# Expert-ranking reduction moved into the softmax helper, earlier exponentials in the wide expert block, and new filler matmuls on the tensor engine

A Trainium2 kernel in raw Bass, reviewed for correctness before it was run.

## The reference

~~~python
import numpy as np
import jax
import jax.numpy as jnp
def _softmax(x, axis=-1):
    return jax.nn.softmax(x, axis=axis)
def _gelu(x):
    return jax.nn.gelu(x, approximate=True)
def _silu(x):
    return jax.nn.silu(x)
def _sigmoid(x):
    return jax.nn.sigmoid(x)
def _layernorm(x, axis=-1, eps=1e-05):
    m = jnp.mean(x, axis=axis, keepdims=True)
    v = jnp.var(x, axis=axis, keepdims=True)
    return (x - m) / jnp.sqrt(v + eps)
def _scatter_add(tgt, idx, src, axis=0):
    return tgt.at[idx].add(src)
def _segment_sum(src, seg, n):
    return jax.ops.segment_sum(src, seg, n)
kernel_name = 'mk_adaln_d2_jaxref_r8_bf8220'
def setup_inputs(seed: int=0):
    np.random.seed(seed)
    _w = jnp.asarray
    def _L0_attn_setup():
        import jax, jax.numpy as jnp
        import numpy as np
        HIDDEN = 256
        HEADS = 16
        HEAD_DIM = HIDDEN // HEADS
        SCALE = 1.0 / np.sqrt(HEAD_DIM).astype(np.float32)
        key = jax.random.key(seed)
        k1, k2, k3, k4, k5 = jax.random.split(key, 5)
        B, QL = (8, 128)
        NB, BS = (32, 128)
        query = jax.random.normal(k1, (B, QL, HIDDEN), dtype=jnp.float32)
        kv_k = jax.random.normal(k2, (NB, BS, HIDDEN), dtype=jnp.float32)
        kv_v = jax.random.normal(k3, (NB, BS, HIDDEN), dtype=jnp.float32)
        Wq = jax.random.normal(k4, (HIDDEN, HIDDEN), dtype=jnp.float32) * (1.0 / np.sqrt(HIDDEN))
        Wo = jax.random.normal(k5, (HIDDEN, HIDDEN), dtype=jnp.float32) * (1.0 / np.sqrt(HIDDEN))
        return {'query': query, 'kv_k': kv_k, 'kv_v': kv_v, 'Wq': Wq, 'Wo': Wo}
    _L0_attn_in = _L0_attn_setup()
    def _L0_ffn_setup():
        import jax, jax.numpy as jnp
        import numpy as np
        B, S, D, E, FF, TOPK = (4, 256, 256, 8, 64, 2)
        key = jax.random.key(seed)
        k0, k1, k2, k3, k4 = jax.random.split(key, 5)
        x = jax.random.normal(k0, (B, S, D), dtype=jnp.float32)
        router_w = jax.random.normal(k1, (E, D), dtype=jnp.float32) * 0.02
        w1 = jax.random.normal(k2, (E, D, FF), dtype=jnp.float32) * 0.02
        w2 = jax.random.normal(k3, (E, FF, D), dtype=jnp.float32) * 0.02
        w3 = jax.random.normal(k4, (E, D, FF), dtype=jnp.float32) * 0.02
        return {'x': x, 'router_w': router_w, 'w1': w1, 'w2': w2, 'w3': w3}
    _L0_ffn_in = _L0_ffn_setup()
    _L0_c = _w((lambda *s: np.random.randn(*s).astype(np.float32) * 0.05)(1, 256))
    _L0_wmod = _w((lambda *s: np.random.randn(*s).astype(np.float32) * 0.05)(256, 6 * 256) * 256 ** (-0.5))
    def _L1_attn_setup():
        import jax, jax.numpy as jnp
        import numpy as np
        B, SQ, H = (2, 256, 256)
        NH = 16
        HN = H // NH
        key = jax.random.key(seed)
        ks = jax.random.split(key, 6)
        query = jax.random.normal(ks[0], (B, SQ, H), dtype=jnp.float32)
        k_in = jax.random.normal(ks[1], (B, SQ, H), dtype=jnp.float32)
        v_in = jax.random.normal(ks[2], (B, SQ, H), dtype=jnp.float32)
        Wqkv = jax.random.normal(ks[3], (3 * H, H), dtype=jnp.float32) * (1.0 / np.sqrt(H))
        Wproj = jax.random.normal(ks[4], (H, H), dtype=jnp.float32) * (1.0 / np.sqrt(H))
        bproj = jnp.zeros((H,), dtype=jnp.float32)
        return {'query': query, 'key': k_in, 'value': v_in, 'Wqkv': Wqkv, 'Wproj': Wproj, 'bproj': bproj}
    _L1_attn_in = _L1_attn_setup()
    def _L1_ffn_setup():
        import jax, jax.numpy as jnp
        import numpy as np
        B, S, D = (2, 256, 256)
        H, HD = (16, 128)
        E, K, I = (16, 6, 176)
        SI = 352
        EPS = 1e-06
        def rmsnorm(x, w):
            v = jnp.mean(jnp.square(x), axis=-1, keepdims=True)
            return x * jax.lax.rsqrt(v + EPS) * w
        key = jax.random.key(seed)
        ks = jax.random.split(key, 14)
        s = 0.02
        return {'hidden_states': jax.random.normal(ks[0], (B, S, D), jnp.float32), 'ln1_w': jnp.ones((D,), jnp.float32), 'ln2_w': jnp.ones((D,), jnp.float32), 'wq': jax.random.normal(ks[1], (D, H * HD), jnp.float32) * s, 'wk': jax.random.normal(ks[2], (D, H * HD), jnp.float32) * s, 'wv': jax.random.normal(ks[3], (D, H * HD), jnp.float32) * s, 'wo': jax.random.normal(ks[4], (H * HD, D), jnp.float32) * s, 'gate_w': jax.random.normal(ks[5], (E, D), jnp.float32) * s, 'eg_w': jax.random.normal(ks[6], (E, I, D), jnp.float32) * s, 'eu_w': jax.random.normal(ks[7], (E, I, D), jnp.float32) * s, 'ed_w': jax.random.normal(ks[8], (E, D, I), jnp.float32) * s, 'sg_w': jax.random.normal(ks[9], (SI, D), jnp.float32) * s, 'su_w': jax.random.normal(ks[10], (SI, D), jnp.float32) * s, 'sd_w': jax.random.normal(ks[11], (D, SI), jnp.float32) * s}
    _L1_ffn_in = _L1_ffn_setup()
    _L1_c = _w((lambda *s: np.random.randn(*s).astype(np.float32) * 0.05)(1, 256))
    _L1_wmod = _w((lambda *s: np.random.randn(*s).astype(np.float32) * 0.05)(256, 6 * 256) * 256 ** (-0.5))
    _d = {'L0_attn_query': _L0_attn_in['query'], 'L0_attn_kv_k': _L0_attn_in['kv_k'], 'L0_attn_kv_v': _L0_attn_in['kv_v'], 'L0_attn_Wq': _L0_attn_in['Wq'], 'L0_attn_Wo': _L0_attn_in['Wo'], 'L0_ffn_router_w': _L0_ffn_in['router_w'], 'L0_ffn_w1': _L0_ffn_in['w1'], 'L0_ffn_w2': _L0_ffn_in['w2'], 'L0_ffn_w3': _L0_ffn_in['w3'], 'L0_c': _L0_c, 'L0_wmod': _L0_wmod, 'L1_attn_key': _L1_attn_in['key'], 'L1_attn_value': _L1_attn_in['value'], 'L1_attn_Wqkv': _L1_attn_in['Wqkv'], 'L1_attn_Wproj': _L1_attn_in['Wproj'], 'L1_attn_bproj': _L1_attn_in['bproj'], 'L1_ffn_ln1_w': _L1_ffn_in['ln1_w'], 'L1_ffn_ln2_w': _L1_ffn_in['ln2_w'], 'L1_ffn_wq': _L1_ffn_in['wq'], 'L1_ffn_wk': _L1_ffn_in['wk'], 'L1_ffn_wv': _L1_ffn_in['wv'], 'L1_ffn_wo': _L1_ffn_in['wo'], 'L1_ffn_gate_w': _L1_ffn_in['gate_w'], 'L1_ffn_eg_w': _L1_ffn_in['eg_w'], 'L1_ffn_eu_w': _L1_ffn_in['eu_w'], 'L1_ffn_ed_w': _L1_ffn_in['ed_w'], 'L1_ffn_sg_w': _L1_ffn_in['sg_w'], 'L1_ffn_su_w': _L1_ffn_in['su_w'], 'L1_ffn_sd_w': _L1_ffn_in['sd_w'], 'L1_c': _L1_c, 'L1_wmod': _L1_wmod}
    _x0 = _d['L0_attn_query']
    _d['L0_attn_query'] = jax.random.normal(jax.random.fold_in(jax.random.key(seed), 1), (1, 1024, 256), dtype=_x0.dtype)
    del _x0
    return _d
def reference(L0_attn_query, L0_attn_kv_k, L0_attn_kv_v, L0_attn_Wq, L0_attn_Wo, L0_ffn_router_w, L0_ffn_w1, L0_ffn_w2, L0_ffn_w3, L0_c, L0_wmod, L1_attn_key, L1_attn_value, L1_attn_Wqkv, L1_attn_Wproj, L1_attn_bproj, L1_ffn_ln1_w, L1_ffn_ln2_w, L1_ffn_wq, L1_ffn_wk, L1_ffn_wv, L1_ffn_wo, L1_ffn_gate_w, L1_ffn_eg_w, L1_ffn_eu_w, L1_ffn_ed_w, L1_ffn_sg_w, L1_ffn_su_w, L1_ffn_sd_w, L1_c, L1_wmod):
    def _L0_attn_ref(query, kv_k, kv_v, Wq, Wo):
        import jax, jax.numpy as jnp
        import numpy as np
        HIDDEN = 256
        HEADS = 16
        HEAD_DIM = HIDDEN // HEADS
        SCALE = 1.0 / np.sqrt(HEAD_DIM).astype(np.float32)
        B, QL, _ = query.shape
        NB, BS, _ = kv_k.shape
        KV = NB * BS
        Q = (query @ Wq.T).reshape(B, QL, HEADS, HEAD_DIM)
        K = kv_k.reshape(KV, HEADS, HEAD_DIM)
        V = kv_v.reshape(KV, HEADS, HEAD_DIM)
        scores = jnp.einsum('bqhd,khd->bhqk', Q, K) * SCALE
        attn = jax.nn.softmax(scores, axis=-1)
        out = jnp.einsum('bhqk,khd->bqhd', attn, V).reshape(B, QL, HIDDEN)
        return out @ Wo.T
    def _L0_ffn_ref(x, router_w, w1, w2, w3):
        import jax, jax.numpy as jnp
        import numpy as np
        B, S, D, E, FF, TOPK = (4, 256, 256, 8, 64, 2)
        bsz, seq, dim = x.shape
        num_experts = router_w.shape[0]
        x_flat = x.reshape(-1, dim)
        expert_scores = x_flat @ router_w.T
        top_scores, selected = jax.lax.top_k(expert_scores, TOPK)
        top_scores = jax.nn.softmax(top_scores.astype(jnp.float32), axis=-1).astype(x.dtype)
        flat_expert_idx = selected.reshape(-1)
        num_tokens_per_expert = jnp.bincount(flat_expert_idx, length=num_experts)
        sorted_indices = jnp.argsort(flat_expert_idx, stable=True)
        scatter_indices = sorted_indices // TOPK
        x_gathered = x_flat[scatter_indices]
        scores_sorted = top_scores.reshape(-1)[sorted_indices]
        xb = x_gathered.astype(jnp.bfloat16)
        gs = num_tokens_per_expert.astype(jnp.int32)
        w1b = w1.astype(jnp.bfloat16)
        w2b = w2.astype(jnp.bfloat16)
        w3b = w3.astype(jnp.bfloat16)
        x1 = jax.lax.ragged_dot(xb, w1b, gs)
        x3 = jax.lax.ragged_dot(xb, w3b, gs)
        h = jax.nn.silu(x1) * x3
        routed = jax.lax.ragged_dot(h, w2b, gs).astype(x.dtype)
        weighted = routed * scores_sorted[:, None]
        out_flat = jnp.zeros_like(x_flat).at[scatter_indices].add(weighted)
        return out_flat.reshape(bsz, seq, dim)
    def _L1_attn_ref(query, key, value, Wqkv, Wproj, bproj):
        import jax, jax.numpy as jnp
        import numpy as np
        B, SQ, H = (2, 256, 256)
        NH = 16
        HN = H // NH
        b, sq, h = query.shape
        nh, hn = (NH, HN)
        norm = 1.0 / jnp.sqrt(jnp.asarray(hn, query.dtype))
        x = jnp.transpose(query, (1, 0, 2)).reshape(sq * b, h)
        mixed = x @ Wqkv.T
        mixed = mixed.reshape(sq, b, nh, 3, hn)
        q = mixed[..., 0, :]
        k = mixed[..., 1, :]
        v = mixed[..., 2, :]
        q = q.reshape(sq, b * nh, hn).transpose(1, 0, 2)
        k = k.reshape(sq, b * nh, hn).transpose(1, 0, 2)
        v = v.reshape(sq, b * nh, hn).transpose(1, 0, 2)
        attn = jnp.einsum('gqd,gkd->gqk', q, k) * norm
        attn = jax.nn.softmax(attn, axis=-1)
        ctx = jnp.einsum('gqk,gkd->gqd', attn, v)
        ctx = ctx.reshape(nh, b, sq, hn)
        ctx = jnp.transpose(ctx, (2, 1, 0, 3)).reshape(sq * b, h)
        out = ctx @ Wproj.T + bproj
        out = out.reshape(sq, b, h)
        return jnp.transpose(out, (1, 0, 2))
    def _L1_ffn_ref(hidden_states, ln1_w, ln2_w, wq, wk, wv, wo, gate_w, eg_w, eu_w, ed_w, sg_w, su_w, sd_w):
        import jax, jax.numpy as jnp
        import numpy as np
        B, S, D = (2, 256, 256)
        H, HD = (16, 128)
        E, K, I = (16, 6, 176)
        SI = 352
        EPS = 1e-06
        def rmsnorm(x, w):
            v = jnp.mean(jnp.square(x), axis=-1, keepdims=True)
            return x * jax.lax.rsqrt(v + EPS) * w
        b, s, d = hidden_states.shape
        x = hidden_states
        h = rmsnorm(x, ln1_w)
        q = (h @ wq).reshape(b, s, H, HD)
        k = (h @ wk).reshape(b, s, H, HD)
        v = (h @ wv).reshape(b, s, H, HD)
        scores = jnp.einsum('bqhd,bkhd->bhqk', q, k) / np.sqrt(HD).astype(np.float32)
        causal = jnp.tril(jnp.ones((s, s), bool))
        scores = jnp.where(causal, scores, jnp.float32(-1000000000.0))
        attn = jax.nn.softmax(scores, axis=-1)
        ao = jnp.einsum('bhqk,bkhd->bqhd', attn, v).reshape(b, s, H * HD) @ wo
        x = x + ao
        h = rmsnorm(x, ln2_w)
        t = h.reshape(-1, d)
        T = t.shape[0]
        logits = t @ gate_w.T
        probs = jax.nn.softmax(logits, axis=-1)
        topv, topi = jax.lax.top_k(probs, K)
        topv = topv / jnp.sum(topv, axis=-1, keepdims=True)
        cw = jnp.zeros((T, E), t.dtype).at[jnp.arange(T)[:, None], topi].add(topv)
        g = jnp.einsum('td,eid->eti', t, eg_w)
        u = jnp.einsum('td,eid->eti', t, eu_w)
        hh = jax.nn.silu(g) * u
        routed = jnp.einsum('eti,edi,te->td', hh, ed_w, cw)
        shared = jax.nn.silu(t @ sg_w.T) * (t @ su_w.T) @ sd_w.T
        out = x + (routed + shared).reshape(b, s, d)
        return out
    x = L0_attn_query
    mod = (_silu(L0_c) @ L0_wmod).reshape(L0_c.shape[0], 6, 1, -1)
    sa, ca, ga, sb, cb, gb = (mod[:, 0], mod[:, 1], mod[:, 2], mod[:, 3], mod[:, 4], mod[:, 5])
    ga = (2 * (ga >= 0) - 1) * jnp.maximum(jnp.abs(ga), 0.25)
    gb = (2 * (gb >= 0) - 1) * jnp.maximum(jnp.abs(gb), 0.25)
    h = _layernorm(x, axis=-1) * (1 + ca) + sa
    x = x + ga * _L0_attn_ref(h, L0_attn_kv_k, L0_attn_kv_v, L0_attn_Wq, L0_attn_Wo)
    h = _layernorm(x, axis=-1) * (1 + cb) + sb
    x = x + gb * _L0_ffn_ref(h, L0_ffn_router_w, L0_ffn_w1, L0_ffn_w2, L0_ffn_w3)
    mod = (_silu(L1_c) @ L1_wmod).reshape(L1_c.shape[0], 6, 1, -1)
    sa, ca, ga, sb, cb, gb = (mod[:, 0], mod[:, 1], mod[:, 2], mod[:, 3], mod[:, 4], mod[:, 5])
    ga = (2 * (ga >= 0) - 1) * jnp.maximum(jnp.abs(ga), 0.25)
    gb = (2 * (gb >= 0) - 1) * jnp.maximum(jnp.abs(gb), 0.25)
    h = _layernorm(x, axis=-1) * (1 + ca) + sa
    x = x + ga * _L1_attn_ref(h, L1_attn_key, L1_attn_value, L1_attn_Wqkv, L1_attn_Wproj, L1_attn_bproj)
    h = _layernorm(x, axis=-1) * (1 + cb) + sb
    x = x + gb * _L1_ffn_ref(h, L1_ffn_ln1_w, L1_ffn_ln2_w, L1_ffn_wq, L1_ffn_wk, L1_ffn_wv, L1_ffn_wo, L1_ffn_gate_w, L1_ffn_eg_w, L1_ffn_eu_w, L1_ffn_ed_w, L1_ffn_sg_w, L1_ffn_su_w, L1_ffn_sd_w)
    return x
_drawn_inputs = setup_inputs
def setup_inputs(seed=0):
    import zlib
    import numpy as np
    out = dict(_drawn_inputs(seed))
    spreads = {'L1_attn_bproj': (0.0, 1.699), 'L1_ffn_ln1_w': (1.0, 0.6), 'L1_ffn_ln2_w': (1.0, 0.6)}
    factors = {'L0_attn_kv_k': 8.0,
     'L0_attn_kv_v': 8.0,
     'L0_attn_Wq': 8.0,
     'L0_attn_Wo': 8.0,
     'L0_ffn_router_w': 8.0,
     'L0_ffn_w1': 8.0,
     'L0_ffn_w2': 8.0,
     'L0_ffn_w3': 8.0,
     'L0_c': 7.41,
     'L0_wmod': 7.815,
     'L1_attn_Wqkv': 2.789,
     'L1_attn_Wproj': 2.75,
     'L1_ffn_wq': 8.0,
     'L1_ffn_wk': 8.0,
     'L1_ffn_wv': 8.0,
     'L1_ffn_wo': 8.0,
     'L1_ffn_gate_w': 8.0,
     'L1_ffn_eg_w': 8.0,
     'L1_ffn_eu_w': 8.0,
     'L1_ffn_ed_w': 8.0,
     'L1_ffn_sg_w': 8.0,
     'L1_ffn_su_w': 8.0,
     'L1_ffn_sd_w': 8.0}
    for name, (base, spread) in spreads.items():
        noise = np.random.default_rng([zlib.crc32(name.encode()), seed]).standard_normal(out[name].shape)
        drawn = base * np.exp(spread * noise) if base else spread * noise
        out[name] = jnp.asarray(drawn.astype(out[name].dtype))
    for name, factor in factors.items():
        out[name] = (out[name] * factor).astype(out[name].dtype)
    return out
~~~

## The kernel before

This version passed the check below.

Parts that the change does not touch are left out, as marked.

~~~python
from contextlib import ExitStack
import numpy as np
import concourse.bass as bass
from concourse import mybir
F32 = mybir.dt.float32
BF16 = mybir.dt.bfloat16
F32R = mybir.dt.float32r
ALU = mybir.AluOpType
ACT = mybir.ActivationFunctionType
AX = mybir.AxisListType
P = 128
T = 1024
TT = T // P
D = 256
DC = D // P
H = 16
HD = 16
QH = 512
STRIP = 64
MROWS = 3
FIRST_ROW, LOW_K = 16, 32
TURN_ROWS = STRIP + MROWS
class Room:
# ... lines 24 to 26 left out
    def end(self):
        for s in self.cleared:
            self.nc.release_semaphore(s)
        numbers = [s.num for s in self.sems]
        self.nc.clear_and_free_semaphores(self.sems)
        self.cleared[:] = [self.nc.alloc_semaphore(name=f"{self.tag}_held{n}", num=n) for n in numbers]
    def sb(self, name, shape, dt=F32):
        return self.ctx.enter_context(self.nc.sbuf_tensor(f"{self.tag}_{name}", shape, dt))
    def sem(self, name):
        self.sems.append(self.nc.alloc_semaphore(name=f"{self.tag}_{name}"))
# ... lines 37 to 39 left out
CLEARED = []
# ... lines 41 to 47 left out
DIRECT = (H - 2, H - 1)
class Merge:
    PARTS = ((0, 8, 0), (8, DIRECT[0], 1))
    PIECES = ((0, 8), (8, 12), (12, DIRECT[0]))
    STEPS = 20
    PAIRS = 12
# ... lines 54 to 168 left out
    def select(self, dve):
        by_strip = self.ident[:, :].rearrange("p (g r) -> p r g", r=32)
        for n in range(2):
            dve.tensor_reduce(self.w_direct[:, n, D:D + 1], by_strip[:, HD:HD + 1, :], AX.X, ALU.add).then_inc(self.sel_ready, 1)
    def reciprocals(self, dve, n):
        rows = self.den_rows(n)
# ... lines 175 to 228 left out
class Attention:
# ... lines 230 to 388 left out
    def make_pick(self, dve):
# ... lines 390 to 393 left out
        for first in (FIRST_ROW, LOW_K):
            dve.tensor_copy(high[:, :, first:first + HD], one.broadcast_to([HD, 2, HD])).then_inc(self.pick_ready, 1)
        dve.tensor_copy(low[:, :, LOW_K + HD:STRIP], one.broadcast_to([HD, 2, HD])).then_inc(self.pick_ready, 1)
    def prepare(self, block):
        @block.gpsimd
# ... lines 399 to 403 left out
    def run(self, block, load_q, load_kr, q_loads, merge, projection, stats, front=None, weights=None, low_weights=None):
# ... lines 405 to 751 left out
        def _(dve):
            def first_pass_chunk(n):
# ... lines 754 to 763 left out
                dve.tensor_reduce(self.max_part[:, u % 2, qt, ch:ch + 1],
                                  psum[:, 2 * (n % 2):2 * (n % 2) + 2, :], AX.XY, ALU.max).then_inc(self.s1_free, 1)
                if c == steps - 1:
                    dve.wait_ge(self.s1_free, n + 1)
# ... lines 768 to 815 left out
        def _(act):
# ... lines 817 to 828 left out
            def load_table():
                act.wait_ge(self.zeros_ready, 1)
                act.activation(self.one[:, :], self.zeros[:, 0:1], ACT.Exp).then_inc(self.table_loaded, 1)
            def put_first_queries(half, bank):
                act.wait_ge(self.q_set, 1)
# ... lines 834 to 843 left out
            else:
# ... lines 845 to 854 left out
                projection.values(act)
            act.wait_ge(self.table_loaded, 1)
            put_row(0)
            for u in range(us):
                for j in range(nkt):
# ... lines 860 to 867 left out
                    act.activation(self.probs[:, p % self.pring, :], psum[:, self.bank_of(self.filling(j)), :],
                                   ACT.Exp).then_inc(self.exp_done, 1)
            if self.long:
                take_sums(us - 1)
            act.activation(self.one[:, :], self.zeros[:, 0:1], ACT.Sqrt).then_inc(self.table_loaded, 1)
            act.wait_ge(self.table_loaded, 2)
LN_EPS = 1e-5
RMS_EPS = 1e-6
class LowWeights:
    def __init__(self, nc, ctx, router_dram, gate_dram, up_dram, down_dram):
        def sb(name, shape, dt=F32):
            return ctx.enter_context(nc.sbuf_tensor(f"low_{name}", shape, dt))
# ... lines 880 to 912 left out
class Front:
    COL_BANK = 6
    ROWS = ((6, 0, 2, 5), (7, 0, 5, 5), (8, 0, 3, 7), (9, 0, 4, 7), (11, 1, 0, 6), (12, 1, 1, 6), (13, 1, 2, 4), (14, 1, 5, 4), (16, 1, 3, 7), (17, 1, 4, 7))
# ... lines 916 to 947 left out
    def register(self, block, attention, c_dram, wmod_dram, ident_dram, x_dram, extra_dram, extra, wq_dram):
# ... lines 949 to 995 left out
        def _(dve):
            done = [0]
            def step(ins, n=1):
                done[0] += n
                ins.then_inc(self.steps, 1)
                dve.wait_ge(self.steps, done[0])
            dve.memset(self.ones_bf[:, :], 1.0).then_inc(self.ones_ready, 1)
            dve.memset(self.ones[:, :], 1.0).then_inc(self.ones_ready, 1)
            dve.wait_ge(self.exp_ready, 1)
            dve.tensor_scalar(self.c_exp[:, :], self.c_exp[:, :], 1.0, None, ALU.add).then_inc(self.silu_steps, 1)
            dve.wait_ge(self.silu_steps, 1)
# ... lines 1007 to 1037 left out
        def _(act):
            act.wait_ge(self.c_loaded, 16)
            act.activation(self.c_exp[:, :], self.c[:, :], ACT.Exp, scale=-1.0).then_inc(self.exp_ready, 1)
            act.wait_ge(self.exp_ready, 1)
            act.wait_ge(self.ones_ready, 2)
            act.activation(self.root[:, :], self.ones[:, 0:1], ACT.Sqrt).then_inc(self.root_table, 1)
# ... lines 1044 to 1129 left out
def load_all(eng, loads, loaded):
    for dst, src in loads:
        eng.dma_start(dst, src).then_inc(loaded, 16)
    if loads:
        eng.wait_ge(loaded, 16 * len(loads))
def keep_busy(pe, psum, ident_bf, n, bank=7):
    for _ in range(n):
        pe.matmul(psum[:, bank, 0:P], ident_bf[:, :], ident_bf[:, :], start=True, stop=True)
# ... lines 1138 to 1283 left out
            dve.wait_ge(self.high_done, n + 1)
            dve.scalar_tensor_tensor(self.lows[i][:, c, cut], self.psum[:, 4 + n % 4, :], 0.25 if i == 0 else 1.0, self.highs[i][:, c, cut],
                                     ALU.mult, ALU.subtract).then_inc(self.low_done, 1)
def rank_experts(dve, scores, n_exp, s, above, rank, best, e, steps, done, less_ready):
    def step(ins):
        done[0] += 1
        ins.then_inc(steps, 1)
        dve.wait_ge(steps, done[0])
    step(dve.tensor_copy(s[:, :, :].rearrange("p t e -> p (t e)"), scores))
    step(dve.tensor_reduce(best[:, :], s[:, :, :], AX.X, ALU.max))
    dve.tensor_tensor(e[:, :, :], s[:, :, :], best[:, :].unsqueeze(2).broadcast_to([P, TT, n_exp]),
                      ALU.subtract).then_inc(less_ready, 1)
    for e_at in range(n_exp):
        for lo, hi, op in ((0, e_at, ALU.is_ge), (e_at, n_exp, ALU.is_gt)):
            if lo < hi:
                dve.tensor_tensor(above[:, :, e_at, lo:hi], s[:, :, lo:hi], s[:, :, e_at:e_at + 1].broadcast_to([P, TT, hi - lo]),
                                  op).then_inc(steps, 1)
                done[0] += 1
    dve.wait_ge(steps, done[0])
    step(dve.tensor_reduce(rank[:, :, :], above[:, :, :, :], AX.X, ALU.add))
def best_softmax(dve, n_exp, top, rank, e, total, steps, done, exp_ready, cw_ready):
    def step(ins):
        done[0] += 1
        ins.then_inc(steps, 1)
        dve.wait_ge(steps, done[0])
    step(dve.tensor_scalar(rank[:, :, :], rank[:, :, :], float(top), None, ALU.is_lt))
    dve.wait_ge(exp_ready, 1)
    step(dve.tensor_tensor(e[:, :, :], e[:, :, :], rank[:, :, :], ALU.mult))
    step(dve.tensor_reduce(total[:, :], e[:, :, :], AX.X, ALU.add))
    step(dve.reciprocal(total[:, :], total[:, :]))
    dve.tensor_tensor(e[:, :, :], e[:, :, :], total[:, :].unsqueeze(2).broadcast_to([P, TT, n_exp]),
                      ALU.mult).then_inc(cw_ready, 1)
def experts_low(nc, psum, h_t, h_bf, scale_col, bias_col, weights, ident, ident_bf, gate, x, stats):
    ff, hid, n_exp, top = 64, 512, 8, 2
    mt = hid // P
    with ExitStack() as ctx:
        normal = Normal(Room(nc, ctx, "n1", CLEARED))
        r = Room(nc, ctx, "low", CLEARED)
        s = r.sb("s", [P, TT, n_exp])
        above = r.sb("above", [P, TT, n_exp, n_exp])
        rank = r.sb("rank", [P, TT, n_exp])
        best = r.sb("best", [P, TT])
        e = r.sb("e", [P, TT, n_exp])
        total = r.sb("total", [P, TT])
        one = r.sb("one", [P, 2])
        w_router, w_bf, w2 = weights.router, weights.up, weights.down
        x1 = r.sb("x1", [P, 2, hid], BF16)
# ... lines 1331 to 1335 left out
        add = r.sb("add", [P, 2, 2 * D])
        s_full, steps, less_ready, exp_ready, cw_ready, one_set, table_loaded = (
            r.sem(n) for n in ("s_full", "steps", "less_ready", "exp_ready", "cw_ready", "one_set", "table_loaded"))
        full, x1_done, x3_done, silu_done = (r.sem(n) for n in ("full", "x1_done", "x3_done", "silu_done"))
        hid_done, hw_done, turned, hid_hi, hid_lo = (r.sem(n) for n in ("hid_done", "hw_done", "turned", "hid_hi", "hid_lo"))
# ... lines 1341 to 1350 left out
        def _(pe):
# ... lines 1352 to 1378 left out
            for t in range(TT):
                if t % 4 == 0:
                    normal.half_ready(pe, t // 4)
                for k in range(DC):
                    mm = pe.matmul(psum[:, 0, t * n_exp:(t + 1) * n_exp], h_t[:, k, t * P:(t + 1) * P], w_router[:, k, :],
                                   start=(k == 0), stop=(k == DC - 1))
            mm.then_inc(s_full, 1)
            up(0)
            up(1)
            keep_busy(pe, psum, ident_bf, 50)
            for t in range(TT + 1):
                if t < TT:
# ... lines 1391 to 1396 left out
        def _(act):
# ... lines 1398 to 1412 left out
            act.wait_ge(one_set, 1)
            act.activation(one[:, 1:2], one[:, 0:1], ACT.Exp).then_inc(table_loaded, 1)
            act.wait_ge(less_ready, 1)
            act.activation(e[:, :, :], e[:, :, :], ACT.Exp).then_inc(exp_ready, 1)
            take_hidden(0)
            silu(0)
            take_hidden(1)
            silu(1)
            for t in range(TT):
                high(t)
                if t + 2 < TT:
                    take_hidden(t + 2)
                    silu(t + 2)
            act.activation(one[:, 1:2], one[:, 0:1], ACT.Sqrt).then_inc(table_loaded, 1)
            act.wait_ge(table_loaded, 2)
        @block.vector
        def _(dve):
            def weigh(t):
# ... lines 1431 to 1436 left out
                dve.tensor_tensor(hid_w[:, t % 2, :].rearrange("p (e f) -> p e f", f=ff), hid_bf[:, t % 2, :].rearrange("p (e f) -> p e f", f=ff),
                                  e[:, t, :].unsqueeze(2).broadcast_to([P, n_exp, ff]), ALU.mult).then_inc(hw_done, 1)
            def low(t):
                dve.wait_ge(hid_hi, t + 1)
# ... lines 1441 to 1445 left out
                    dve.wait_ge(x_done, i - 1)
                dve.tensor_tensor(add[:, i % 2, :].rearrange("p (a n) -> p a n", n=D),
                                  psum[:, y_bank(i), :].rearrange("p (a n) -> p a n", n=D),
                                  gate.unsqueeze(1).broadcast_to([P, 2, D]), ALU.mult).then_inc(add_done, 1)
                dve.wait_ge(add_done, i + 1)
                dve.tensor_tensor(x[:, 2 * i:2 * i + 2, :], x[:, 2 * i:2 * i + 2, :],
                                  add[:, i % 2, :].rearrange("p (a n) -> p a n", n=D), ALU.add).then_inc(x_done, 1)
            def statistics(i):
                dve.wait_ge(x_done, i + 1)
                for t in (2 * i, 2 * i + 1):
                    dve.bn_stats(stats[:, t, :], x[:, t, :]).then_inc(stats_done, 1)
            dve.memset(one[:, 0:1], 0.0).then_inc(one_set, 1)
            for i in range(2):
                normal.half_ready(dve, i)
                dve.tensor_copy(h_bf[:, :, i * 512:(i + 1) * 512], h_t[:, :, i * 512:(i + 1) * 512]).then_inc(cast, 1)
            dve.wait_ge(s_full, 1)
            done = [0]
            rank_experts(dve, psum[:, 0, 0:TT * n_exp], n_exp, s, above, rank, best, e, steps, done, less_ready)
            best_softmax(dve, n_exp, top, rank, e, total, steps, done, exp_ready, cw_ready)
            dve.wait_ge(cw_ready, 1)
            for t in range(TT):
                weigh(t)
                if t > 0:
                    low(t - 1)
                if t >= 3 and t % 2 == 1:
                    add_pair((t - 3) // 2)
            low(TT - 1)
            for i in range(TT // 2 - 1):
                statistics(i)
            add_pair(TT // 2 - 1)
            statistics(TT // 2 - 1)
            dve.wait_ge(stats_done, TT)
            dve.wait_ge(cast, 2)
FH, FD = 16, 128
EXPERTS, TOP, HIDDEN = 16, 6, 176
SHARED = 2 * HIDDEN
UNITS = EXPERTS * HIDDEN + SHARED
UT = -(-UNITS // P)
PARTS = [(0, 0), (0, 1), (1, 0)]
FF_SCALE = 1.0 / float(np.sqrt(np.float32(FD)))
class WideWeights:
    def __init__(self, nc, ctx, qk_dram, wv_dram, wo_dram):
        def sb(name, shape, dt=F32):
            return ctx.enter_context(nc.sbuf_tensor(f"wide_{name}", shape, dt))
# ... lines 1490 to 1520 left out
def wide_attention(nc, psum, x, stats, scale_row, bias_row, scale_col, weights, mask_dram, ident, ident_bf, x2, rstd2, loads):
# ... lines 1522 to 1527 left out
    pieces = len(plan)
    slots = TT
    head_slots = 8
    iters = FH // 2
    wn = 2 * DC * FD
    with ExitStack() as ctx:
# ... lines 1534 to 1547 left out
        junk = r.sb("junk", [P, 2, D])
        one = r.sb("one", [P, 1])
        xn = probs[:, :, :].rearrange("p a n -> p (a n)").rearrange("p (t n) -> p t n", n=D)
        den = r.sb("den", [P, 2, TT])
# ... lines 1552 to 1567 left out
        def bank_pair(i):
            return psum[:, 2 * (i % 2):2 * (i % 2) + 2, :].rearrange("p a n -> p (a n)")
        def walk(eng, slot):
            many = 4 * slots
            for p in range(head_slots):
# ... lines 1573 to 1621 left out
        def _(pool):
# ... lines 1623 to 1634 left out
            def split_wo(it, h):
                split(it, h, 2, wo, h % 2, wo_in, D, wo_loaded, wo_hi, wo_lo,
                      (wo_full, it * slots + 4 * (h - 1)))
            for first, count in ((qk_hi, 2), (qk_lo, 2), (wv_hi, 1), (wv_lo, 1), (wo_hi, 2), (wo_lo, 2)):
                pool.sem_inc(first, count)
# ... lines 1640 to 1646 left out
        def _(pe):
# ... lines 1648 to 1669 left out
            def scores(it, h, i):
                par, n = h % 2, (i + 1) * P
                if 8 * h + i >= 2:
                    pe.wait_ge(exp_done, it * (2 * slots) + (slots * h + i - 1))
                if i == 0 or i == 4:
                    pe.wait_ge(proj_lo, it * pieces + max(pieces_to("q", h, i // 4), pieces_to("k", h, i // 4)))
# ... lines 1676 to 1680 left out
            def turn(it, h, i):
                pe.wait_ge(exp_done, it * (2 * slots) + (slots * h + i + 1))
                for part in range(turned_banks(i)):
                    if h > 0 or i > 4 * part:
                        pe.wait_ge(pt_lo, it * (2 * turned_head) + (turned_to(h, i - 1, part) if i > 4 * part else turned_to(h - 1, slots - 1, part)))
                    for j in range(4 * part, min(4 * part + 4, i + 1)):
                        mm = pe.transpose(psum[:, 4 + part, (j % 4) * P:(j % 4 + 1) * P],
                                          probs[:, i % 2, j * P:(j + 1) * P], ident[:, :])
                    mm.then_inc(turned, 1)
            def times_v(it, h, half):
                par = h % 2
                if h > 0 or half > 0:
                    pe.wait_ge(wo_taken, it * (2 * slots) + (slots * h + 4 * half))
                pe.wait_ge(pt_lo, it * (2 * turned_head) + turned_to(h, 4 * half + 3, half))
                pe.wait_ge(proj_lo, it * pieces + pieces_to("v", h, 1 + 2 * half))
# ... lines 1696 to 1700 left out
            def times_wo(it, h, pair):
# ... lines 1702 to 1704 left out
                else:
                    pe.wait_ge(wo_taken, it * (2 * slots) + (slots * h + 2 * pair))
                if pair == 0:
                    pe.wait_ge(wo_lo, it * 2 + (h + 1))
                for n in range(2):
                    at = (2 * (pair % 2) + n) * P
                    mm = product(psum[:, 7, n * D:(n + 1) * D], lambda a: ao[:, a, at:at + P], lambda b: wo[:, par, b, :], True, True)
                mm.then_inc(wo_full, 1)
            def slot(it, p, n):
                tile, piece, past, use = tile_of(p, n), piece_in(p, n), tile_of(p - 2, n), bank7(p, n)
                if tile:
                    scores(it, *tile)
                if use and use[1] == "av":
                    times_v(it, use[0], use[2])
                if piece:
                    project(it, *piece)
                if past:
                    turn(it, *past)
                if use and use[1] == "wo":
                    times_wo(it, use[0], use[2])
            keep_busy(pe, psum, ident_bf, 105)
            for t in range(TT):
                if t % 2 == 0:
                    pe.wait_ge(even_ready, t // 2 + 1)
                else:
                    pe.wait_ge(odd_ready, t // 2 + 1)
                for c in range(DC):
                    mm = pe.transpose(psum[:, 2 * c + t // 4, (t % 4) * P:(t % 4 + 1) * P], xn[:, t, c * P:(c + 1) * P], ident[:, :])
                mm.then_inc(turned_t, 1)
            keep_busy(pe, psum, ident_bf, 25)
            pe.wait_ge(t_lo, DC)
            for n, what in enumerate("qk"):
                project(0, n, what, 0, 0, 6 + n)
            pe.wait_ge(t_lo, 2 * DC)
            walk(pe, slot)
            keep_busy(pe, psum, ident_bf, 15, 4)
        def piece_of(what, h, at, part):
            if what == "v":
# ... lines 1743 to 1750 left out
        def _(act):
# ... lines 1752 to 1759 left out
            def slot(it, p, n):
                tile, piece, past, use = tile_of(p - 1, n), piece_in(p - 1, n), tile_of(p - 3, n), bank7(p - 1, n)
                if piece:
                    take_projection(it, *piece)
                if past:
                    take_turned(it, *past)
                if use and use[1] == "av":
                    act.wait_ge(av_full, it * 4 + (2 * use[0] + use[2] + 1))
                    act.activation(ao[:, 0, :], psum[:, 7, :], ACT.Copy).then_inc(ao_hi, 1)
                if tile:
                    h, i = tile
                    act.wait_ge(max_ready, it * (2 * slots) + (slots * h + i + 1))
                    act.activation(probs[:, i % 2, 0:(i + 1) * P], bank_pair(i)[:, 0:(i + 1) * P], ACT.Exp,
                                   bias=neg_max[:, i:i + 1], accum_out=den[:, h % 2, i:i + 1]).then_inc(exp_done, 1)
            act.wait_ge(var_ready, 1)
# ... lines 1775 to 1801 left out
            high(0)
            act.activation(one[:, :], zero[:, :], ACT.Exp).then_inc(table_loaded, 1)
            act.wait_ge(table_loaded, 1)
            high(1)
            for n, what in enumerate("qk"):
                take_projection(0, n, what, 0, 0, 6 + n)
            walk(act, slot)
            act.activation(one[:, :], zero[:, :], ACT.Sqrt).then_inc(last_table, 1)
            act.wait_ge(last_table, 1)
            for t in range(TT):
                act.wait_ge(wo_taken, (FH - 1) * slots + t + 1)
                if t >= 2:
                    act.wait_ge(last_squared, t - 1)
# ... lines 1815 to 1818 left out
        def _(dve):
# ... lines 1820 to 1823 left out
            def add_wo(it, h, pair):
                par = h % 2
                dve.wait_ge(wo_full, it * slots + (4 * h + pair + 1))
                if pair % 2 == 0:
                    dve.wait_ge(rec_done, it * 4 + (2 * h + pair // 2 + 1))
# ... lines 1829 to 1832 left out
            def invert(it, h, half):
                dve.wait_ge(exp_done, it * (2 * slots) + (slots * h + 4 * (half + 1)))
                cut = slice(4 * half, 4 * (half + 1))
                dve.reciprocal(rec[:, h % 2, cut], den[:, h % 2, cut]).then_inc(rec_done, 1)
# ... lines 1837 to 1840 left out
            def slot(it, p, n):
                tile, piece, past, use = tile_of(p - 1, n), piece_in(p - 1, n), tile_of(p - 3, n), bank7(p - 1, n)
                if tile:
                    h, i = tile
                    dve.wait_ge(sc_full, it * (2 * slots) + (slots * h + i + 1))
                    last = bank_pair(i)[:, i * P:(i + 1) * P]
                    dve.tensor_tensor(last, last, mask[:, :], ALU.add).then_inc(masked, 1)
                    dve.wait_ge(masked, it * (2 * slots) + (slots * h + i + 1))
                    dve.tensor_reduce(neg_max[:, i:i + 1], bank_pair(i)[:, 0:(i + 1) * P], AX.X, ALU.max,
                                      negate=True).then_inc(max_ready, 1)
# ... lines 1851 to 1854 left out
                if use and use[1] == "av":
                    dve.wait_ge(ao_hi, it * 4 + (2 * use[0] + use[2] + 1))
                    dve.tensor_tensor(ao[:, 1, :], psum[:, 7, :], ao[:, 0, :], ALU.subtract).then_inc(ao_lo, 1)
                    invert(it, use[0], use[2])
# ... lines 1859 to 1911 left out
def experts_high(nc, psum, x2, rstd, scale_col, h_t, w_router, gu_in, dn_in, gu_dram, down_dram, cw_dram, ident, ident_bf, gate, x, out_dram):
# ... lines 1913 to 1923 left out
    with ExitStack() as ctx:
# ... lines 1925 to 1953 left out
        cw_ready, cw_turned, cw_steps, cw_stored = (r.sem(n) for n in ("cw_ready", "cw_turned", "cw_steps", "cw_stored"))
        one_set, table_loaded = r.sem("one_set"), r.sem("table_loaded")
        block = r.block()
        def walk(eng, position, between):
            for k in range(head_pos):
                position(0, k)
                if k in between:
                    between[k]()
            with eng.Fori(0, iters) as it:
                for k in range(head_pos, head_pos + 4):
                    position(it, k)
            for k in range(head_pos + 4 * iters, n_pos):
                position(0, k)
        @block.sync
        def _(sp):
# ... lines 1969 to 1997 left out
        def _(pe):
            def down(it, k):
# ... lines 2000 to 2010 left out
                mm.then_inc(down_done, 1)
            def position(it, k):
                tile, half = place(k)
                par = tile % 2
# ... lines 2015 to 2026 left out
                    for c in range(DC):
                        for n, (a, b) in enumerate(PARTS):
                            at = (i * DC + c) * P
                            mm = pe.matmul(psum[:, 2 * (k % 2) + i, :], gu[:, par, a, at:at + P],
                                           t_parts[:, b, c, half * 512:(half + 1) * 512],
                                           start=(c == 0 and n == 0), stop=(c == DC - 1 and n == len(PARTS) - 1))
                mm.then_inc(gu_full, 1)
                if k == n_pos - 1:
                    down(it, k - 1)
                elif k >= lag:
                    down(it, k - lag)
                if k == n_pos - 2:
                    down(it, k - 1)
            def turn_weights():
                pe.wait_ge(cw_ready, 1)
                for t in range(TT):
                    mm = pe.transpose(psum[0:n_exp, 5 + 2 * (t // 4), (t % 4) * P:(t % 4 + 1) * P], e[:, t, :], ident[:, :])
                mm.then_inc(cw_turned, 1)
            keep_busy(pe, psum, ident_bf, 45, 0)
            for t in range(TT):
                if t % 2 == 0:
                    pe.wait_ge(even_ready, t // 2 + 1)
                else:
                    pe.wait_ge(odd_ready, t // 2 + 1)
                for c in range(DC):
                    mm = pe.transpose(psum[:, 4 + 2 * c + t // 4, (t % 4) * P:(t % 4 + 1) * P], xn[:, t, c * P:(c + 1) * P], ident[:, :])
                mm.then_inc(turned_t, 1)
            keep_busy(pe, psum, ident_bf, 12, 0)
            for half in range(2):
                pe.wait_ge(h_act, half + 1)
                pe.wait_ge(h_dve, half + 1)
                for t in range(4 * half, 4 * half + 4):
                    for k in range(DC):
                        mm = pe.matmul(psum[:, 3, t * n_exp:(t + 1) * n_exp], h_t[:, k, t * P:(t + 1) * P], w_router[:, k, :],
                                       start=(k == 0), stop=(k == DC - 1))
            mm.then_inc(s_full, 1)
            walk(pe, position, {2: turn_weights})
            def turn_results(half):
                pe.wait_ge(y_taken, DC * (half + 1))
                for t in range(4 * half, 4 * half + 4):
                    for c in range(DC):
                        mm = pe.transpose(psum[:, t // 2, (t % 2) * D + c * P:(t % 2) * D + (c + 1) * P],
                                          y_t[:, c, t * P:(t + 1) * P], ident[:, :])
                    mm.then_inc(y_turned, 1)
            turn_results(0)
            down(0, n_pos - 1)
            turn_results(1)
        @block.scalar
        def _(act):
            def split_gu(it, n):
                if n >= 1:
                    act.wait_ge(w_loaded[n % 2], it * 32 + 32 * ((n + 1) // 2))
                if n >= 2:
                    act.wait_ge(gu_full, it * 4 + (2 * n - 2))
# ... lines 2081 to 2085 left out
            def take_results(half):
                act.wait_ge(down_done, n_pos - 2 + 2 * half)
                for c in range(DC):
                    act.activation(y_t[:, c, half * 512:(half + 1) * 512], psum[:, 4 + 2 * c + half, :], ACT.Copy).then_inc(y_taken, 1)
            def position(it, k):
                act.wait_ge(gu_full, it * 4 + (k + 1))
                act.activation(silu[:, k % 2, :], psum[:, 2 * (k % 2), :], ACT.Silu).then_inc(silu_done, 1)
# ... lines 2093 to 2102 left out
                if k == n_pos - 2:
                    take_results(0)
            def silu_table(n):
                act.activation(one[:, 1:2], one[:, 0:1], ACT.Silu).then_inc(table_loaded, 1)
                act.wait_ge(table_loaded, n)
            def exponentials():
                act.wait_ge(less_ready, 1)
                act.activation(e[:, :, :], e[:, :, :], ACT.Exp).then_inc(exp_ready, 1)
                silu_table(2)
            for t in range(1, TT, 2):
                act.activation(xn[:, t, :], x2[:, t, :], ACT.Copy, scale=rstd[:, t:t + 1]).then_inc(odd_ready, 1)
            split_gu(0, 0)
            for half in range(2):
                act.wait_ge(turned_t, 4 * half + 4)
                act.activation(h_t[:, 0, half * 512:(half + 1) * 512], psum[:, 4 + half, :], ACT.Copy, scale=scale_col[:, 0:1]).then_inc(h_act, 1)
            for half in range(2):
                act.wait_ge(h_dve, half + 1)
                for c in range(DC):
                    act.activation(t_parts[:, 0, c, half * 512:(half + 1) * 512], psum[:, 4 + 2 * c + half, :], ACT.Copy,
                                   scale=scale_col[:, c:c + 1]).then_inc(t_hi, 1)
            split_dn(0, 0)
            act.wait_ge(one_set, 1)
            silu_table(1)
            walk(act, position, {0: exponentials})
            take_results(1)
        @block.gpsimd
        def _(pool):
            def split(it, n):
                par = n % 2
                pool.wait_ge(gu_hi, it * 2 + (n + 1))
                pool.tensor_tensor(gu[:, par, 1, :], gu_in[:, par, :], gu[:, par, 0, :], ALU.subtract).then_inc(gu_lo, 1)
                pool.wait_ge(dn_hi, it * 2 + (n + 1))
                pool.tensor_tensor(dn[:, par, 1, :], dn_in[:, par, :], dn[:, par, 0, :], ALU.subtract).then_inc(dn_lo, 1)
            pool.memset(cw_t[:, :], 1.0).then_inc(cw_steps, 1)
            pool.memset(one[:, 0:1], 0.0).then_inc(one_set, 1)
            def residual(i):
                tiles = slice(2 * i, 2 * i + 2)
                pool.tensor_tensor(x2[:, tiles, :], x2[:, tiles, :], gate.unsqueeze(1).broadcast_to([P, 2, D]), ALU.mult).then_inc(x2_gated, 1)
                pool.wait_ge(x2_gated, i + 1)
                pool.tensor_tensor(x[:, tiles, :], x[:, tiles, :], x2[:, tiles, :], ALU.add).then_inc(x2_added, 1)
            for n in range(3):
                split(0, n)
# ... lines 2145 to 2152 left out
        @block.vector
        def _(dve):
            def position(it, k):
                tile, half = place(k)
                par = tile % 2
                dve.wait_ge(silu_done, it * 4 + (k + 1))
                if k < free:
                    dve.tensor_tensor(hid[:, k % 2, :], silu[:, k % 2, :], psum[:, 2 * (k % 2) + 1, :], ALU.mult).then_inc(hid_done, 1)
                else:
                    dve.tensor_tensor(prod[:, k % 2, :], silu[:, k % 2, :], psum[:, 2 * (k % 2) + 1, :], ALU.mult).then_inc(prod_done, 1)
                    if half == 0:
                        dve.wait_ge(cw_loaded[par], it * 32 + 32 * (tile // 2))
                    dve.wait_ge(prod_done, it * 4 + (k + 1 - free))
                    dve.tensor_tensor(hid[:, k % 2, :], prod[:, k % 2, :], cw[:, par, half * 512:(half + 1) * 512], ALU.mult).then_inc(hid_done, 1)
                dve.wait_ge(hid_hi, it * 4 + (k + 1))
                dve.tensor_tensor(hid_parts[:, k % 4, 1, :], hid[:, k % 2, :], hid_parts[:, k % 4, 0, :], ALU.subtract).then_inc(hid_lo, 1)
            done = [0]
            def weights():
                best_softmax(dve, n_exp, top, rank, e, total, steps, done, exp_ready, cw_ready)
            def take_weights():
                dve.wait_ge(cw_turned, 1)
                dve.wait_ge(cw_steps, 1)
                for half in range(2):
                    dve.tensor_copy(cw_t[0:n_exp, half * 512:(half + 1) * 512], psum[0:n_exp, 5 + 2 * half, :]).then_inc(cw_steps, 1)
            for t in range(0, TT, 2):
                dve.tensor_scalar(xn[:, t, :], x2[:, t, :], rstd[:, t:t + 1], None, ALU.mult).then_inc(even_ready, 1)
            for half in range(2):
                dve.wait_ge(turned_t, 4 * half + 4)
                dve.tensor_scalar(h_t[:, 1, half * 512:(half + 1) * 512], psum[:, 6 + half, :], scale_col[:, 1:2], None, ALU.mult).then_inc(h_dve, 1)
            for half in range(2):
                for c in range(DC):
                    dve.wait_ge(t_hi, DC * half + c + 1)
                    cut = slice(half * 512, (half + 1) * 512)
                    dve.scalar_tensor_tensor(t_parts[:, 1, c, cut], psum[:, 4 + 2 * c + half, :], scale_col[:, c:c + 1], t_parts[:, 0, c, cut],
                                             ALU.mult, ALU.subtract).then_inc(t_lo, 1)
            dve.wait_ge(s_full, 1)
            rank_experts(dve, psum[:, 3, 0:TT * n_exp], n_exp, s, above, rank, best, e, steps, done, less_ready)
            walk(dve, position, {0: weights, 1: take_weights})
            dve.wait_ge(x2_added, TT // 2)
            for i in range(TT // 2):
# ... lines 2193 to 2198 left out
def adaln_two_layers(nc, i, out):
    CLEARED.clear()
    with ExitStack() as ctx:
        def sb(name, shape, dt=F32):
            return ctx.enter_context(nc.sbuf_tensor(name, shape, dt))
        def scratch(name, shape, dt=F32):
            return nc.dram_tensor(name, shape, dt, kind="Internal").ap()
        psum = ctx.enter_context(nc.psum_tensor("psum", [P, 8, 512], F32))
# ... lines 2207 to 2225 left out
        with ExitStack() as part:
            with ExitStack() as core:
                low_weights.semaphores(nc, core)
                attention = Attention(nc, core, psum, ident, ident_bf, "a0", nk0 // P, 3, o0, i["k0"], i["v0"])
                q_high = core.enter_context(nc.sbuf_tensor("q_high", [P, DC, T], F32R))
                q_low = core.enter_context(nc.sbuf_tensor("q_low", [P, DC, T], F32R))
# ... lines 2232 to 2235 left out
                wq = core.enter_context(nc.sbuf_tensor("wq", [P, DC, 1, D], F32))
# ... lines 2237 to 2241 left out
        with ExitStack() as part:
            h_bf = part.enter_context(nc.sbuf_tensor("h_bf", [P, DC, T], BF16))
            experts_low(nc, psum, h_t, h_bf, mod_col[:, 6:8], mod_col[:, 4:6], low_weights, ident, ident_bf, gates[:, 1, :], x, stats)
        low_part.close()
        with ExitStack() as part:
            weights = WideWeights(nc, part, i["wqk2"], i["wv2"], i["wo2"])
            with ExitStack() as core:
                weights.semaphores(nc, core)
                v_sb = core.enter_context(nc.sbuf_tensor("v_sb", [P, H, TT, HD], F32))
                attention = Attention(nc, core, psum, ident, ident_bf, "a1", T // P, 4, o1, v_sb=v_sb)
                q_high, q_low, k_high, k_low = (core.enter_context(nc.sbuf_tensor(f"{n}1", [P, DC, T], F32R))
# ... lines 2253 to 2258 left out
                with ExitStack() as front:
                    wqkv = front.enter_context(nc.sbuf_tensor("wqkv", [P, DC, 3, D], F32))
# ... lines 2261 to 2269 left out
            x2 = part.enter_context(nc.sbuf_tensor("x2", [P, TT, D], F32))
            rstd2 = part.enter_context(nc.sbuf_tensor("rstd2", [P, TT], F32))
            gu_in = part.enter_context(nc.sbuf_tensor("gu_in", [P, 2, 2 * DC * P], F32))
            dn_in = part.enter_context(nc.sbuf_tensor("dn_in", [P, 2, D], F32))
            w_router = part.enter_context(nc.sbuf_tensor("w_router1", [P, DC, EXPERTS], F32))
# ... lines 2275 to 2313 left out
def kernel(**inputs):
# ... lines 2315 to 2318 left out
    aps = {k: nc.dram_tensor(f"in_{k}", v.shape, mybir.dt.from_np(v.dtype), kind="ExternalInput").ap()
           for k, v in arrays.items()}
    out = nc.dram_tensor("out", (T, D), F32, kind="ExternalOutput").ap()
# ... lines 2322 to 2325 left out
~~~

## The change

The change shortens the start of the wide expert block. The rank reduction moves out of `rank_experts` into `best_softmax`, so it runs after the first position, and the Exp table is loaded and the router exponentials taken before the main walk, leaving one switch to Silu. It also re-tunes the dummy matmuls that keep the tensor engine's clock up. The opening burst in `experts_high` shrinks, short fillers follow each router tile, and fillers precede the last output-projection products of the wide attention, where the engine would otherwise idle.

~~~diff
--- before.py
+++ after.py
@@ -1298,15 +1298,15 @@
             if lo < hi:
                 dve.tensor_tensor(above[:, :, e_at, lo:hi], s[:, :, lo:hi], s[:, :, e_at:e_at + 1].broadcast_to([P, TT, hi - lo]),
                                   op).then_inc(steps, 1)
                 done[0] += 1
-    dve.wait_ge(steps, done[0])
-    step(dve.tensor_reduce(rank[:, :, :], above[:, :, :, :], AX.X, ALU.add))
-def best_softmax(dve, n_exp, top, rank, e, total, steps, done, exp_ready, cw_ready):
+def best_softmax(dve, n_exp, top, above, rank, e, total, steps, done, exp_ready, cw_ready):
     def step(ins):
         done[0] += 1
         ins.then_inc(steps, 1)
         dve.wait_ge(steps, done[0])
+    dve.wait_ge(steps, done[0])
+    step(dve.tensor_reduce(rank[:, :, :], above[:, :, :, :], AX.X, ALU.add))
     step(dve.tensor_scalar(rank[:, :, :], rank[:, :, :], float(top), None, ALU.is_lt))
     dve.wait_ge(exp_ready, 1)
     step(dve.tensor_tensor(e[:, :, :], e[:, :, :], rank[:, :, :], ALU.mult))
     step(dve.tensor_reduce(total[:, :], e[:, :, :], AX.X, ALU.add))
@@ -1460,9 +1460,9 @@
                 dve.tensor_copy(h_bf[:, :, i * 512:(i + 1) * 512], h_t[:, :, i * 512:(i + 1) * 512]).then_inc(cast, 1)
             dve.wait_ge(s_full, 1)
             done = [0]
             rank_experts(dve, psum[:, 0, 0:TT * n_exp], n_exp, s, above, rank, best, e, steps, done, less_ready)
-            best_softmax(dve, n_exp, top, rank, e, total, steps, done, exp_ready, cw_ready)
+            best_softmax(dve, n_exp, top, above, rank, e, total, steps, done, exp_ready, cw_ready)
             dve.wait_ge(cw_ready, 1)
             for t in range(TT):
                 weigh(t)
                 if t > 0:
@@ -1720,8 +1720,10 @@
                     project(it, *piece)
                 if past:
                     turn(it, *past)
                 if use and use[1] == "wo":
+                    if p >= 2 * slots + 4:
+                        keep_busy(pe, psum, ident_bf, 22 if use[2] == 2 else 16, 0)
                     times_wo(it, use[0], use[2])
             keep_busy(pe, psum, ident_bf, 105)
             for t in range(TT):
                 if t % 2 == 0:
@@ -2041,9 +2043,9 @@
                 pe.wait_ge(cw_ready, 1)
                 for t in range(TT):
                     mm = pe.transpose(psum[0:n_exp, 5 + 2 * (t // 4), (t % 4) * P:(t % 4 + 1) * P], e[:, t, :], ident[:, :])
                 mm.then_inc(cw_turned, 1)
-            keep_busy(pe, psum, ident_bf, 45, 0)
+            keep_busy(pe, psum, ident_bf, 18, 0)
             for t in range(TT):
                 if t % 2 == 0:
                     pe.wait_ge(even_ready, t // 2 + 1)
                 else:
@@ -2058,9 +2060,11 @@
                 for t in range(4 * half, 4 * half + 4):
                     for k in range(DC):
                         mm = pe.matmul(psum[:, 3, t * n_exp:(t + 1) * n_exp], h_t[:, k, t * P:(t + 1) * P], w_router[:, k, :],
                                        start=(k == 0), stop=(k == DC - 1))
-            mm.then_inc(s_full, 1)
+                    if t == TT - 1:
+                        mm.then_inc(s_full, 1)
+                    keep_busy(pe, psum, ident_bf, 2, 0)
             walk(pe, position, {2: turn_weights})
             def turn_results(half):
                 pe.wait_ge(y_taken, DC * (half + 1))
                 for t in range(4 * half, 4 * half + 4):
@@ -2121,10 +2125,12 @@
                     act.activation(t_parts[:, 0, c, half * 512:(half + 1) * 512], psum[:, 4 + 2 * c + half, :], ACT.Copy,
                                    scale=scale_col[:, c:c + 1]).then_inc(t_hi, 1)
             split_dn(0, 0)
             act.wait_ge(one_set, 1)
-            silu_table(1)
-            walk(act, position, {0: exponentials})
+            act.activation(one[:, 1:2], one[:, 0:1], ACT.Exp).then_inc(table_loaded, 1)
+            act.wait_ge(table_loaded, 1)
+            exponentials()
+            walk(act, position, {})
             take_results(1)
         @block.gpsimd
         def _(pool):
             def split(it, n):
@@ -2167,9 +2173,9 @@
                 dve.wait_ge(hid_hi, it * 4 + (k + 1))
                 dve.tensor_tensor(hid_parts[:, k % 4, 1, :], hid[:, k % 2, :], hid_parts[:, k % 4, 0, :], ALU.subtract).then_inc(hid_lo, 1)
             done = [0]
             def weights():
-                best_softmax(dve, n_exp, top, rank, e, total, steps, done, exp_ready, cw_ready)
+                best_softmax(dve, n_exp, top, above, rank, e, total, steps, done, exp_ready, cw_ready)
             def take_weights():
                 dve.wait_ge(cw_turned, 1)
                 dve.wait_ge(cw_steps, 1)
                 for half in range(2):
~~~

## The check

The check is the build for the chip, then a run in the instruction-level simulator with its race detector on. The run must end, and the outputs must be finite and agree with the reference within bounds. The ways it can end:

A. it passes
B. a data race: two accesses to the same memory (SBUF, PSUM or DRAM) that nothing orders, a PSUM bank conflict among them
C. a semaphore race: a wait that different increments can meet, or an increment or clear that is not ordered with a wait and can change what the wait sees
D. deadlock or hang: instructions wait on each other for ever, whether the build finds the cycle, the simulator stops, or the run times out
E. NaN or inf turns up in an output or on the way
F. wrong values: finite, but they differ from the reference by more than the check allows
G. a read of memory that was never written or still holds another tile's data, or an access out of bounds
H. the build refuses the kernel: no space, an operand or instruction that the hardware rules do not allow, or a check of the builder such as low-precision accumulation
I. the chip stops the program with an error

## The review, before the run

**Moved reduction.** The comparisons still increment `steps`. `best_softmax` now begins with `dve.wait_ge(steps, done[0])` on the shared `done` list, then reduces `above` into `rank`. In `experts_high`, `position(0, 0)` runs in between, and its visible lines touch neither `above`, `rank`, `s` nor `e`. Both callers pass `above`. Safe.

**Exponentials.** `table_loaded` goes to 1 with the dummy Exp, which is waited at 1, then to 2 inside `silu_table(2)`. `e` is written by VectorE (`less_ready`), rewritten by ScalarE (`exp_ready`), then read by VectorE. `one[:, 0:1]` is covered by `one_set`.

**Deadlock.** ScalarE now waits for `less_ready` before its walk. That needs `s_full`, which needs `h_act` and `h_dve`; VectorE also needs all of `t_hi`. ScalarE has issued its share of these earlier. VectorE needs `silu_done` only after `rank_experts`. No cycle.

**Router fillers.** `keep_busy(pe, psum, ident_bf, 2, 0)` writes bank 0. The logits are in bank 3 and the transposed tiles in banks 4 to 7. Bank 0 is next written by the gate/up matmuls on the same engine. `s_full` is on the last real matmul, before the filler. Every filler falls between complete accumulation groups. Safe.

**Wide-attention fillers.** This is the place that deserves the least trust. `if p >= 2 * slots + 4` means p >= 20, and the filler writes `psum[:, 0, 0:128]`. Scores live in `bank_pair(i)`: banks 0 and 1 for even i, banks 2 and 3 for odd i.

In the drain (tiles end at p = 15) the write is harmless. `turn` has already waited on `exp_done` for tiles 6 and 7 of the last head, so bank 0 is free.

The same `slot` also runs inside the hardware loop. The rest of `walk` is not shown, but the visible lines fix its shape:
- The prologue is `range(head_slots)`, p = 0..7.
- Counts advance by `it * (2 * slots)`, so one trip covers 16 slots and the body should be p = 8..23.
- Guards such as `if h > 0 or half > 0` and `if 8 * h + i >= 2` drop waits only for the very first uses, which fits a loop that names the next pair's first head h = 2.

So p = 20..23 occurs on every trip, with head-2 tiles live.

Does a "wo" use fall there? Head 1's second half needs tile i = 7, issued at p = 15, turned at 17 and taken in ScalarE and VectorE slot 18. Its `times_v` is therefore at p of about 18 or 19. Pairs 2 and 3 come after that and before head 2's first `times_v`, at p = 22 or 23. They land around p = 20 to 22. The expression `22 if use[2] == 2 else 16` agrees that pair 2 occurs at p >= 20.

Take p = 20. `scores` for (2, 4) fills bank 0 and 128 columns of bank 1 and raises `sc_full`. `turn` waits only for tile (2, 2). The filler then writes identity products over bank 0, columns 0..127. Meanwhile VectorE reduces `bank_pair(i)[:, 0:(i + 1) * P]` and ScalarE exponentiates it. Nothing makes TensorE wait for `max_ready` or `exp_done` of tile (2, 4).

At p = 21 tile 5 uses banks 2 and 3, and its `exp_done` wait covers only tile 3. Tile 4 is still being read from bank 0. At p = 22 tile 6 has just refilled bank 0. Each possible placement is an unordered write against reads.

The Trainium skill's PSUM page says a TensorE write and another engine's access to one bank and quadrant must be separated by a semaphore, even at disjoint columns. Here the columns overlap too, so scores would also be corrupted. The race detector should speak before the values are compared.

The guard tests only p, although `n` (apparently `many` in the loop and smaller in the drain) could separate the two. The remaining doubt is the hidden body of `walk`.

**Numerics, shapes, initialisation.** Arithmetic is otherwise unchanged. Operand slices are legal, and `ident_bf` was already used this way.

A 0.21, B 0.67, C 0.01, D 0.02, E 0.01, F 0.06, G 0.01, H 0.01, I 0.00

Forecast: B

## The result

The version failed with a data race.

~~~text
PsumBankConflict: PSUM bank conflict (core 0): DVE READ(psum) and the earlier PE WRITE(psum) both use PSUM bank 0, partitions 0-31, and nothing orders them: the earlier instruction is PE instruction #6527 and engine DVE is only synchronized with PE instructions through #6499. Two engines may not access one 2048-byte PSUM bank within the same 32-partition quadrant at the same time, reads included and whether or not their bytes overlap (here partitions 0-127 on PE and 0-127 on DVE): the bank is one single-ported RAM per partition and the hardware does not arbitrate. On trn2 the NEFF runs to completion and NRT reports TRAINIUM_NC_ERROR_TYPE_PSUM_COLLISION (NRT_EXEC_COMPLETED_WITH_ERR, code 1004), a colliding read can return corrupted data and a colliding Activation or DVE write is mostly dropped; measured for every pairing of a PE write, an Activation read or write and a DVE read or write in one block, clean across quadrants and across banks. Order the two with a semaphore wait, or put them on different banks. (neuron-cc's scheduler fences such pairs, in a pass concourse does not run; Tile serializes the accesses to each PSUM bank.)
Prior Instruction I-16984 :  PE Matmult out=[dt.float32@psum_set:[[4096, 128], [1, 128]]] in=[dt.bfloat16@ident_bf_set:[[128, 128], [1, 128]], dt.bfloat16@ident_bf_set:[[128, 128], [1, 128]]] start_tensor_calc=True stop_tensor_calc=True tile_size=(128, 128) tile_position=(0, 0) 
Current Instruction I-18278 : DVE TensorReduce wait:S[wide_masked]>=R[DVE_tmp_18273] out=[dt.float32@wide_neg_max_set+4:[[8, 128], [1, 1]]] in=[dt.float32@psum_set:[[4096, 128], [1, 640]]] op=AluOpType.max axis=AxisListType.X negate=True  update:S[wide_max_ready]++1
~~~

## The repair

A later version passed the same check. Against the failing version:

~~~diff
--- before.py
+++ after.py
@@ -1715,20 +1715,20 @@
                 if tile:
                     scores(it, *tile)
                 if use and use[1] == "av":
                     times_v(it, use[0], use[2])
                 if piece:
                     project(it, *piece)
                 if past:
                     turn(it, *past)
                 if use and use[1] == "wo":
-                    if p >= 2 * slots + 4:
-                        keep_busy(pe, psum, ident_bf, 22 if use[2] == 2 else 16, 0)
+                    if n == 2 * slots and p >= n + 4:
+                        keep_busy(pe, psum, ident_bf, 22 if use[2] == 2 else 16, 4)
                     times_wo(it, use[0], use[2])
             keep_busy(pe, psum, ident_bf, 105)
             for t in range(TT):
                 if t % 2 == 0:
                     pe.wait_ge(even_ready, t // 2 + 1)
                 else:
                     pe.wait_ge(odd_ready, t // 2 + 1)
                 for c in range(DC):
                     mm = pe.transpose(psum[:, 2 * c + t // 4, (t % 4) * P:(t % 4 + 1) * P], xn[:, t, c * P:(c + 1) * P], ident[:, :])
~~~

## Why

**The fault.** These two lines were added to `slot` on the tensor engine:

`if p >= 2 * slots + 4:`
`keep_busy(pe, psum, ident_bf, 22 if use[2] == 2 else 16, 0)`

With `slots = TT = 8` the guard is p >= 20. Each filler matmul writes `psum[:, 0, 0:P]`, which is bank 0, columns 0 to 127. Score tiles with even i live in `bank_pair(i)`, banks 0 and 1. The guard tests p alone. The same `slot` also serves the repeated part of the walk, where tiles are still being scored at those p.

**What the message fixes.**
- The prior instruction is a PE matmul of `ident_bf` by `ident_bf` into the first 128 columns of `psum`. Among the calls shown, only the new filler puts `keep_busy` on bank 0 in this block.
- The current instruction reads 640 columns, which is 5 * 128, and writes `neg_max` at offset 4. It is therefore `dve.tensor_reduce(neg_max[:, i:i + 1], ...)` with i = 4.
- The mask add of that tile touches columns 512 to 639, which is bank 1 only. The reduction starts at column 0, so it is VectorE's first access to bank 0 for this tile.
- The wait threshold sits in a register, which fits a call inside the hardware loop.

**Why nothing orders them.** Tile (2, 4) serves as the example.
- `scores(2, 4)` waits for `exp_done` at 8 * 2 + 4 - 1 = 19, which covers tiles up to (2, 2).
- `turn(2, 2)` waits for the same 19.
- The filler itself waits for nothing, and the waits of `times_wo` come after it.
- The first `exp_done` count that covers tile (2, 4) is 21, in `scores(2, 6)`.

VectorE waits for `sc_full`, which covers the scores matmuls but not the filler issued behind them. The tool agrees: VectorE is synchronised with PE through #6499, while the filler is #6527. The filler is also issued with `start=True`, so it can overwrite scores that have not yet been reduced or exponentiated.

**The repair.** The part that cures the fault is `if n == 2 * slots and p >= n + 4:`. The walk defines `many = 4 * slots`, which is 32, so the loop appears to pass n = 32 and the drain n = 16. On that reading the filler runs only when no tile is left to score. By p = 17 of the drain, `turn` of the last tile has waited for all 16 exponentials of the pair, so both bank pairs are free. This removes the conflicting write and does not merely quiet the checker.

The bank change from 0 to 4 would not be a cure alone. Inside the loop `turn` writes bank 4 just before the filler (bank 5 too for i of 4 and above), and nothing shown makes the filler wait until the other engines have taken those results (not run). With the new guard, bank 0 also looks safe by the waits shown (not run). In the drain, bank 4 should be free once `times_v` has waited for `pt_lo` on the last tile. The passing run supports that.

The moved reduction, the earlier exponentials and the fillers in `experts_high` are unchanged by the repair, and the later version passed with them.

**Not settled.** The bodies of `tile_of` and `bank7`, and most of `walk`, are not printed. The head, the loop trip and the exact p of the reported pair therefore remain a reconstruction, as does whether #6527 belongs to the burst of 22 or of 16.

## On a chip

Yes, it can do harm. The Trainium skill's PSUM page says a TensorE write at the same time as a VectorE or ScalarE read of one bank and quadrant raises `PSUM_COLLISION`, ends with status 1004 and can return wrong data, and the tool text repeats this. By the code, even without a same-cycle collision the filler can replace 128 columns of live scores before they are used; no chip run is shown.

## The review in hindsight

The review forecast B and named the right lines, bank and tile. The deciding step was to ask what else runs `slot` at p >= 20. It inferred the loop body p = 8..23 from `range(head_slots)` and the 16-slot count advance, then compared the `exp_done` counts with the tile in bank 0. Its sentence "Nothing makes TensorE wait for `max_ready` or `exp_done` of tile (2, 4)" is the fault, and the reported reduction has i = 4.

It also saw that `n` could separate the loop from the drain, which is what the repair uses. It left p = 20, 21 or 22 open; the 640-column read rules out a filler that follows `scores` of tile 6. That was an honest gap rather than a flaw.

## What to carry to other kernels

When dummy matmuls are added to a body that serves both a pipelined loop and its drain, check the guard in each caller and not only in the one it was meant for. Treat every filler as a real PSUM write: list who still reads that bank, and find the wait on the tensor engine that covers the last reader. A semaphore raised by the real matmul says nothing about a filler issued behind it. Moving the filler to another bank calls for the same check of that bank, open accumulation groups included.
